# A change to a kernel

A Trainium2 kernel in raw Bass. Each change is traced through the code before it is run; then its result is given, and at the end why.

## The inputs

From the reference program:

~~~python
kernel_name = 'mk_xattn_ffn_d1_seqx_r4_750c02'
~~~

The reference program's inputs, by name, type and shape:

~~~text
x: float32 [16, 128, 512]
ctx_2048: float32 [16, 128, 512]
L0_xattn_w_in: float32 [384, 128]
L0_xattn_b_in: float32 [384]
L0_xattn_w_out: float32 [128, 128]
L0_xattn_b_out: float32 [128]
L0_xattn_w_ct: float32 [128, 128]
L0_xattn_b_ct: float32 [128]
L0_ffn_Wr: float32 [16, 512]
L0_ffn_bias: float32 [16]
L0_ffn_Wg: float32 [16, 512, 256]
L0_ffn_Wu: float32 [16, 512, 256]
L0_ffn_Wd: float32 [16, 256, 512]
L0_ffn_sWg: float32 [512, 256]
L0_ffn_sWu: float32 [512, 256]
L0_ffn_sWd: float32 [256, 512]
~~~

## The kernel

This version passes the check below. Parts that the changes do not touch are left out, as marked.

~~~python
from contextlib import ExitStack
import concourse.bass as bass
from concourse import mybir
F32 = mybir.dt.float32
BF16 = mybir.dt.bfloat16
FR = mybir.dt.float32r
I32 = mybir.dt.int32
ALU = mybir.AluOpType
ACT = mybir.ActivationFunctionType
AX = mybir.AxisListType
P = 128
SEQS, T = 16, 512
HEADS, D = 8, 16
LOCAL = 64
QB = T // P
EPS = 1e-5
EXPERTS, INNER = 16, 256
TOKENS = SEQS * P
GROUP = 64
SUB = P // GROUP
SLOTS = 2 * TOKENS // GROUP + EXPERTS - 1
BLOCKS = -(-SLOTS // SUB)
Q_PARTS = (0, 0, 1, 0, 1, 2)
K_PARTS = (0, 1, 0, 2, 1, 0)
STACK = 6 * D
UNITS = 2 * QB
RING = 4
WD_RING = 3
FIRST_UNIT, LAST_UNIT = -25, UNITS * (SEQS - 1) + 40
DRAIN, DRAINED = UNITS * (SEQS - 1) + 20, 6
MASKED = -1e38
C_ID, C_IOTA, C_REV, C_TILE, C_ONE, C_ROW1, C_SPARE, C_HALF, C_END = 0, 128, 256, 272, 304, 320, 321, 322, 323
B_ID, B_MASK, B_TRI, B_ONES, B_SEL, B_ZERO, B_END = 0, 128, 384, 512, 640, 896, 1152
W_Q, W_K, W_V, W_O, W_CT, W_R, W_BIAS, W_END = 0, 128, 256, 384, 640, 768, 832, 840
BQ, BK, BV0, BV1, BO, BCT, BR = range(W_BIAS, W_BIAS + 7)
TABLE = 5 * BLOCKS
class Turn:
    def __init__(self, first, trip, step):
        self.first, self.trip, self.step = first, trip, step
        self.n = first if isinstance(trip, int) and trip == 0 else trip * step + first
        self.buf = first % step
        self.round = trip + first // step
    def plus(self, d):
        return Turn(self.first + d, self.trip, self.step)
def after(eng, sem, count):
    if isinstance(count, int) and count <= 0:
        return
    eng.wait_ge(sem, count)
def at(unit, offset):
    n, rest = divmod(unit - offset, UNITS)
    return n if rest == 0 and 0 <= n < SEQS else None
def piece(unit, offset):
    n, j = divmod(unit - offset, UNITS)
    return (n, j) if 0 <= n < SEQS else None
# ... lines 55 to 57 left out
def xattn_moe_kernel(nc, x, ctx_in, const_f, const_b, w_small, w_gu, w_d, sw_gu, sw_d, out):
    es = ExitStack()
    with es:
        def sb(name, shape, dt=F32):
            return es.enter_context(nc.sbuf_tensor(name, shape, dt))
        def sem(name):
            return es.enter_context(nc.semaphore(name))
        xn_rows = nc.dram_tensor("xn_rows", (TOKENS, T), F32).ap()
        out_rows = out.rearrange("a p t -> (a p) t")
        X = sb("X", [P, SEQS, T])
# ... lines 68 to 71 left out
        cf = sb("cf", [P, C_END])
        cb = sb("cb", [P, B_END], BF16)
        logits = sb("logits", [P, SEQS, EXPERTS])
        swd = sb("swd", [P, 2, T])
        rows = sb("rows", [P, 3, T])
# ... lines 77 to 128 left out
        top = sb("top", [P, 2, SEQS])
        pick = sb("pick", [P, 2, SEQS])
        hot = sb("hot", [P, 2, SEQS, EXPERTS], BF16)
        tmp = sb("tmp", [P, SEQS, EXPERTS])
        member = sb("member", [P, SEQS, EXPERTS], BF16)
        count = sb("count", [P, 4, EXPERTS])
# ... lines 135 to 155 left out
        scratch = X[:, 0:4, :].rearrange("p a t -> p (a t)")
        hot_row = scratch[:, 0:512].bitcast(BF16).rearrange("p (q r) -> p q r", q=8)
        hot_col = scratch[:, 512:512 + 4 * TABLE].bitcast(BF16).rearrange("p (q g b) -> p q g b", q=8, g=5)
        before = scratch[:, 0:SLOTS * EXPERTS].rearrange("p (b e) -> p b e", b=SLOTS)
        table = scratch[:, 1500:1500 + TABLE]
        hot_block = scratch[:, 1750:1750 + 4 * BLOCKS].bitcast(BF16).rearrange("p (q b) -> p q b", q=8)
        bank = [es.enter_context(nc.psum_tensor(f"bank{i}", [P, 512], F32)) for i in range(8)]
# ... lines 163 to 168 left out
        max_in = [sem(f"max_in{i}") for i in range(RING)]
        xn_stored = [sem(f"xn_stored{i}") for i in range(3)]
        experts_in = sem("experts_in")
        rows_in = [sem(f"rows_in{i}") for i in range(2)]
        wd_in, wd_copied = sem("wd_in"), sem("wd_copied")
        y_stored = [sem(f"y_stored{i}") for i in range(2)]
        gathered = [sem(f"gathered{i}") for i in range(3)]
# ... lines 176 to 200 left out
        t_mm, t_ready, gu_mm, silu_ready, act_ready, at_mm, at_ready, dn_mm, y_ready = (
            sem(s) for s in ("t_mm", "t_ready", "gu_mm", "silu_ready", "act_ready", "at_mm", "at_ready",
                             "dn_mm", "y_ready"))
        route, shifted, exp_done = sem("route"), sem("shifted"), sem("exp_done")
        ranks_read, counts_read = sem("ranks_read"), sem("counts_read")
        half_ready = sem("half_ready")
        member_ready, rank_mm, hot_blocks, hot_ready, table_mm, tables_ready = (
            sem(s) for s in ("member_ready", "rank_mm", "hot_blocks", "hot_ready", "table_mm", "tables_ready"))
# ... lines 209 to 213 left out
        STACK_DMAS = 6 * 16
        DVE, PE, POOL, SP, SCALAR = (sem(f"passed_{e}") for e in ("dve", "pe", "pool", "sp", "scalar"))
# ... lines 216 to 307 left out
        def _(pool):
# ... lines 309 to 363 left out
            def step(U):
                if (n := at(U, -24)) is not None:
                    inverse_deviation(0, n, mom1, eps1, rstd1)
                    mean_shift(n)
                if (n := at(U, 30)) is not None:
                    gate(n)
                if (n := at(U, 7)) is not None:
                    split_max(n)
                if (n := at(U, 35)) is not None:
                    inverse_deviation(1, n, mom2, eps2, rstd2)
                if p := piece(U, 11):
                    cut_band(*p)
                if (n := at(U, -11)) is not None:
                    third_part(n, qres, qparts, q_p2, q_p3)
                if (n := at(U, -7)) is not None:
                    third_part(n, kres, kparts, k_p2, k_p3)
                if (n := at(U, 23)) is not None:
                    split_reciprocals(n)
                for b, unit in enumerate((-6, 2, 8, 9)):
                    if U == unit:
                        ones_rows(b)
            for U in range(FIRST_UNIT, LAST_UNIT + 1):
                step(U)
            pool.wait_ge(tables_ready, 1)
            def gather(j):
                if j < 2:
                    pool.wait_ge(t_mm, SEQS - 1 + j)
                elif j > 2:
                    pool.wait_ge(t_mm, SEQS + j - 2)
                nc.gpsimd.indirect_dma_start(
                    rows[:, j % 3, :], None, xn_rows[:, :],
                    bass.IndirectOffsetOnAxis(ap=gather_i[:, j:j + 1], axis=0),
                    bounds_check=TOKENS - 1, oob_is_err=True).then_inc(gathered[j % 3], 16)
            def add_group(j, g):
                seen = pool.value_load(order_i[0:1, SUB * j + g:SUB * j + g + 1], min_val=16, max_val=16 * BLOCKS)
                if g == 0:
                    pool.wait_ge(y_ready, SEQS + j + 1)
                    if j > 0:
                        stand(pool, POOL, added[(j - 1) % 2], seen)
# ... lines 403 to 411 left out
            AHEAD = 5
# ... lines 413 to 426 left out
        def _(pe):
# ... lines 428 to 539 left out
            def step(U):
                if p := piece(U, -1):
                    scores(*p, 0)
                if p := piece(U, 11):
                    shifted_scores(*p, 0)
                    shifted_scores(*p, 1)
                if p := piece(U, -1):
                    scores(*p, 1)
                if (p := piece(U, 14)) and p[1] % 2 == 0:
                    attend_values(p[0], p[1])
                    attend_values(p[0], p[1] + 1)
                if (n := at(U, 32)) is not None:
                    mix_channels(n)
                if (n := at(U, 8)) is not None:
                    turn_max(n)
                if (n := at(U, 1)) is not None:
                    project_v(n)
                if (n := at(U, 26)) is not None:
                    spread_reciprocals(n)
                if (n := at(U, -13)) is not None:
                    project_q(n)
                if (n := at(U, 28)) is not None:
                    project_out(n, 0)
                if (n := at(U, 29)) is not None:
                    project_out(n, 1)
                if (n := at(U, 38)) is not None:
                    turn_xn2(n)
                if (n := at(U, 39)) is not None:
                    router(n)
                if (n := at(U, -9)) is not None:
                    project_k(n)
                if U == DRAIN:
                    pe.wait_ge(rowmax, 2 * UNITS * SEQS)
                    pe.wait_ge(shared_in, 32)
                    turn_rows(Turn(0, 0, 2), True)
                if DRAIN < U <= DRAIN + 3 * DRAINED:
                    drain_shared(*divmod(U - DRAIN - 1, 3))
# ... lines 577 to 599 left out
                    last.then_inc(gu_mm, 1)
            tb, gb, ab, yb, rb = bank[0:2], bank[2:4], bank[4], bank[5:7], bank[7]
            def turn_rows(k, shared):
                if shared:
                    held = k.buf
                    pe.wait_ge(rows_in[held], 16 * (k.round + 1))
                else:
                    held = (k.n - SEQS) % 3
                    pe.wait_ge(gathered[held], 16 * ((k.n - SEQS) // 3 + 1))
                after(pe, t_ready, k.n - 1)
                for c in range(4):
                    last = nc.tensor.transpose(tb[k.buf][:, P * c:P * c + P], rows[:, held, P * c:P * c + P], ident)
                last.then_inc(t_mm, 1)
# ... lines 613 to 620 left out
            def first_expert(k):
                return pe.value_load(expert_i[0:1, bass.ds((k.n - SEQS) * SUB, 1)], min_val=0, max_val=EXPERTS - 1)
# ... lines 623 to 632 left out
            def turn_act(k):
                pe.wait_ge(act_ready, k.n + 1)
                after(pe, at_ready, k.n - 1)
                for c in range(2):
                    o = INNER * k.buf + P * c
                    last = nc.tensor.transpose(ab[:, o:o + P], act_in[:, k.buf, P * c:P * c + P], ident)
                last.then_inc(at_mm, 1)
            def down(k, out_bank=None):
                to = yb[k.buf] if out_bank is None else out_bank
                pe.wait_ge(at_ready, k.n + 1)
                after(pe, y_ready, k.n - 1)
                for c in range(2):
                    last = mm(to[:], actT[:, k.buf, c, :], swd[:, c, :], start=(c == 0), stop=(c == 1))
                last.then_inc(dn_mm, 1)
            def wd_place(k):
                return pe.value_load(place_i[0:1, (k.n - SEQS) * SUB:(k.n - SEQS) * SUB + 1], min_val=0,
                                     max_val=WD_RING - 1)
# ... lines 650 to 656 left out
                    last = mm(yb[k.buf][GROUP:P, :], actT[:, k.buf, c, GROUP:P], wd_half[:, c, :],
                              start=(c == 0), stop=(c == 1))
                last.then_inc(dn_mm, 1)
            def ranks():
                pe.wait_ge(member_ready, 1)
                tri, ones = cb[:, B_TRI:B_TRI + P], cb[:, B_ONES:B_ONES + P]
                m = member[:].rearrange("p n e -> p (n e)")
                mm(rb[:, 0:256], tri, m, start=True, stop=False)
                for t in range(SEQS - 1):
                    later = SEQS - 1 - t
                    last = mm(rb[:, 16 * (t + 1):256].rearrange("p (n e) -> p n e", e=EXPERTS), ones,
                              member[:, t:t + 1, :].to_broadcast([P, later, EXPERTS]),
                              start=False, stop=(later == 1))
                last.then_inc(rank_mm, 1)
            def counts():
                ones = cb[:, B_ONES:B_ONES + P]
                pe.wait_ge(ranks_read, 1)
                for t in range(SEQS):
                    last = mm(rb[:, 0:EXPERTS], ones, member[:, t, :], start=(t == 0), stop=(t == SEQS - 1))
                last.then_inc(rank_mm, 1)
                pe.wait_ge(counts_read, 1)
                mm(rb[:, 0:TABLE], ones, cb[:, B_ZERO:B_ZERO + TABLE], start=True,
                   stop=False).then_inc(table_mm, 1)
            def chunk(trip):
                pe.wait_ge(hot_ready, trip + 1)
                for q in range(8):
                    last = mm(rb[:, 0:TABLE], hot_row[:, q, :], hot_col[:, q, :, :].rearrange("p g b -> p (g b)"),
                              start=False, stop=False)
                last.then_inc(table_mm, 1)
            def tables():
                mm(rb[:, 0:TABLE], cb[:, B_ONES:B_ONES + P], cb[:, B_ZERO:B_ZERO + TABLE], start=False,
                   stop=True).then_inc(table_mm, 1)
            for U in range(FIRST_UNIT, LAST_UNIT + 1):
                step(U)
            pe.wait_ge(l_ready, SEQS)
            def pe_step(k):
                gate_up(k, k.plus(-1))
                turn_rows(k.plus(1), not (isinstance(k.n, int) and k.n == SEQS - 1))
                down(k.plus(-1))
            def routed_step(k, expert, place):
                routed_gate_up(k, expert)
                if k.n == SEQS:
                    down(k.plus(-1))
                else:
                    routed_down(k.plus(-1), place)
                place = wd_place(k)
                if k.n + 1 < SEQS + BLOCKS:
                    expert = first_expert(k.plus(1))
                turn_act(k)
                if k.n + 2 < SEQS + BLOCKS:
                    turn_rows(k.plus(2), False)
                return expert, place
            for k in range(DRAINED, 9):
                pe_step(Turn(k, 0, 2))
            ranks()
            pe_step(Turn(9, 0, 2))
            counts()
            for k in range(10, 12):
                pe_step(Turn(k, 0, 2))
            chunk(0)
            chunk(1)
            pe_step(Turn(12, 0, 2))
            chunk(2)
            chunk(3)
            tables()
            for k in range(13, 16):
                pe_step(Turn(k, 0, 2))
            turn_act(Turn(15, 0, 2))
            turn_rows(Turn(17, 0, 2), False)
            pe.wait_ge(experts_in, 16 * EXPERTS)
            pe.wait_ge(tables_ready, 1)
            expert = first_expert(Turn(SEQS, 0, 2))
            place = None
# ... lines 730 to 733 left out
        def _(act):
# ... lines 735 to 790 left out
            def step(U):
                if (n := at(U, 30)) is not None:
                    rectify(n)
                if (n := at(U, 39)) is not None:
                    xn2_out(n)
                if (n := at(U, -12)) is not None:
                    first_q(n)
                if (n := at(U, -11)) is not None:
                    second_q(n)
                if (n := at(U, -8)) is not None:
                    first_k(n)
                if (n := at(U, -7)) is not None:
                    second_k(n)
                if (n := at(U, 2)) is not None:
                    values_out(n)
                if (n := at(U, -21)) is not None:
                    normalise1(n)
                if (n := at(U, 21)) is not None:
                    copy_out(n, 0)
                    copy_out(n, 1)
                if p := piece(U, 11):
                    exponentials(*p)
                if U == DRAIN - 4:
                    for k in range(2):
                        act.wait_ge(xn_stored[k], 16)
                        load_rows(Turn(k, 0, 2))
                drain_shared(U - DRAIN)
            def drain_shared(i):
# ... lines 819 to 824 left out
                    rows_copy(Turn(0, 0, 2))
                if rest == 0 and 0 <= b < DRAINED:
                    rows_copy(Turn(b + 1, 0, 2))
                b, rest = divmod(i + 6, 3)
                if rest == 0 and 2 <= b <= DRAINED + 1:
                    act.wait_ge(xn_stored[b % 3], 16 * (b // 3 + 1))
                    load_rows(Turn(b, 0, 2))
                b, rest = divmod(i - 7, 3)
# ... lines 833 to 835 left out
            act.wait_ge(setup, 6)
            act.dma_start(out_rows[TOKENS:TOKENS + P, :], y_out[:, 1, :]).then_inc(spare_stored, 16)
            def load_rows(k):
                after(act, t_mm, k.n - 1)
                act.dma_start(rows[:, k.buf, :], xn_rows[bass.ds(k.n * P, P), :]).then_inc(rows_in[k.buf], 16)
            def rows_copy(k):
                act.wait_ge(t_mm, k.n + 1)
                after(act, gu_mm, k.n - 1)
                nc.scalar.copy(rowsT[:, k.buf, :, :].rearrange("p a b -> p (a b)"),
                               tb[k.buf][:]).then_inc(t_ready, 1)
# ... lines 846 to 850 left out
            def result(k):
                j = k.n - SEQS
                act.wait_ge(dn_mm, k.n + 1)
                if j < 2:
                    act.wait_ge(y_stored[j], 16 * (SEQS // 2))
                else:
                    act.wait_ge(added[j % 2], 32 * (j // 2))
                nc.scalar.activation(y_out[:, k.buf, :], yb[k.buf][:], ACT.Copy,
                                     scale=gate_of[:, j:j + 1]).then_inc(y_ready, 1)
            def silu(k):
                act.wait_ge(gu_mm, k.n + 1)
                after(act, at_mm, k.n - 1)
                nc.scalar.activation(act_in[:, k.buf, :], gb[k.buf][:, 0:INNER], ACT.Silu).then_inc(silu_ready, 1)
# ... lines 864 to 870 left out
            def step_experts(k, load, store):
                act_copy(k.plus(-1))
                rows_copy(k.plus(1))
                if load:
                    load_rows(k.plus(2))
                silu(k)
                if store:
                    store_shared(k.plus(-1))
            for b in range(3):
                act.wait_ge(xn_stored[b], 16 * len(range(b, SEQS - 1, 3)))
            for k in range(DRAINED, SEQS - 3):
                step_experts(Turn(k, 0, 2), True, True)
            act.wait_ge(xn_stored[(SEQS - 1) % 3], 16 * len(range((SEQS - 1) % 3, SEQS, 3)))
            step_experts(Turn(SEQS - 3, 0, 2), True, True)
            step_experts(Turn(14, 0, 2), False, True)
            def step_routed(k):
                silu(k)
                if k.n == SEQS:
# ... lines 889 to 917 left out
        def _(dve):
# ... lines 919 to 994 left out
            def step(U):
                if p := piece(U, -1):
                    maximum(*p, 0)
                if (n := at(U, 40)) is not None:
                    logits_out(n)
                if (n := at(U, -8)) is not None:
                    residue_k(n)
                if (n := at(U, 33)) is not None:
                    add_attention(n)
                if (n := at(U, 9)) is not None:
                    max_rows(n)
                if (n := at(U, 34)) is not None:
                    second_moments(n)
                if (n := at(U, 27)) is not None:
                    normalise_out(n)
                if (n := at(U, -12)) is not None:
                    residue_q(n)
                if (n := at(U, 36)) is not None:
                    normalise2(n)
                if (n := at(U, -25)) is not None:
                    first_moments(n)
                if (n := at(U, 23)) is not None:
                    reciprocals(n)
                if p := piece(U, -1):
                    maximum(*p, 1)
                drain_shared(U - DRAIN)
# ... lines 1021 to 1031 left out
            def link(ins):
                linked[0] += 1
                ins.then_inc(route, 1)
                dve.wait_ge(route, linked[0])
            def each(ap):
                return ap.unsqueeze(2).to_broadcast([P, SEQS, EXPERTS])
            def flat(ap):
                return ap.rearrange("p a b -> p (a b)")
            def routing_choice():
                rev = cf[:, C_REV:C_REV + EXPERTS].unsqueeze(1).to_broadcast([P, SEQS, EXPERTS])
                dve.wait_ge(l_ready, SEQS)
                link(v.tensor_reduce(pick[:, 0, :], logits[:], AX.X, ALU.max))
                v.tensor_tensor(logits[:], logits[:], each(pick[:, 0, :]), ALU.subtract).then_inc(shifted, 1)
                dve.wait_ge(exp_done, 1)
                link(v.tensor_reduce(pick[:, 0, :], logits[:], AX.X, ALU.add))
                link(v.reciprocal(pick[:, 1, :], pick[:, 0, :]))
                link(v.tensor_tensor(logits[:], logits[:], each(pick[:, 1, :]), ALU.mult))
                for k in range(2):
                    link(v.tensor_reduce(top[:, k, :], logits[:], AX.X, ALU.max))
                    link(v.tensor_tensor(tmp[:], logits[:], each(top[:, k, :]), ALU.is_equal))
                    link(v.tensor_tensor(tmp[:], tmp[:], rev, ALU.mult))
                    link(v.tensor_reduce(pick[:, k, :], tmp[:], AX.X, ALU.max))
                    link(v.tensor_tensor(hot[:, k, :, :], rev, each(pick[:, k, :]), ALU.is_equal))
                    if k == 0:
                        activate(Turn(DRAINED, 0, 2))
                    if k == 0:
                        link(v.scalar_tensor_tensor(flat(logits[:]), flat(hot[:, 0, :, :]), -2.0,
                                                    flat(logits[:]), ALU.mult, ALU.add))
                v.tensor_tensor(member[:], hot[:, 0, :, :], hot[:, 1, :, :], ALU.add).then_inc(member_ready, 1)
            def copy_ranks():
                dve.wait_ge(rank_mm, 1)
                v.tensor_copy(flat(tmp[:]), rb[:, 0:256]).then_inc(ranks_read, 1)
            def copy_counts():
                dve.wait_ge(ranks_read, 1)
                dve.wait_ge(rank_mm, 2)
                v.tensor_copy(count[:, 0, :], rb[:, 0:EXPERTS]).then_inc(counts_read, 1)
            def routing_gates():
                link(v.tensor_tensor(pick[:, 0, :], top[:, 0, :], top[:, 1, :], ALU.add))
                link(v.tensor_scalar(pick[:, 0, :], pick[:, 0, :], 1e-9, None, ALU.add))
                link(v.reciprocal(pick[:, 1, :], pick[:, 0, :]))
                link(v.tensor_tensor(top[:], top[:], pick[:, 1:2, :].to_broadcast([P, 2, SEQS]), ALU.mult))
                gates = flat(top[:])
                link(v.tensor_copy(gate_parts[:, 0, :], gates))
                link(v.tensor_tensor(gate_res[:], gates, gate_parts[:, 0, :], ALU.subtract))
                link(v.tensor_copy(gate_parts[:, 1, :], gate_res[:]))
                link(v.tensor_tensor(gate_parts[:, 2, :], gate_res[:], gate_parts[:, 1, :], ALU.subtract))
                v.tensor_copy(vals[:, :, 2:5], gate_parts[:].rearrange("p g q -> p q g"))
                v.tensor_copy(vals[:, :, 0:1], cf[:, C_TILE:C_TILE + 32].unsqueeze(2))
                link(v.tensor_copy(vals[:, :, 1:2],
                                   cf[:, C_ROW1:C_ROW1 + 1].unsqueeze(1).to_broadcast([P, 2 * SEQS, 1])))
            def routing_slots():
                dve.wait_ge(counts_read, 1)
                link(v.tensor_scalar(count_i[:], count[:, 0, :], float(GROUP - 1), None, ALU.add))
                link(v.tensor_scalar(count_i[:], count_i[:], GROUP.bit_length() - 1, None, ALU.arith_shift_right))
                link(v.tensor_copy(count[:, 1, :], count_i[:]))
                link(v.tensor_tensor_scan(count[:, 2, :], cf[:, C_ONE:C_ONE + EXPERTS], count[:, 1, :], 0.0,
                                          ALU.mult, ALU.add))
                link(v.tensor_tensor(count[:, 3, :], count[:, 2, :], count[:, 1, :], ALU.subtract))
                link(v.tensor_scalar(count[:, 3, :], count[:, 3, :], float(GROUP), None, ALU.mult))
                link(v.tensor_tensor(tmp[:], tmp[:],
                                     count[:, 3:4, :].to_broadcast([P, SEQS, EXPERTS]), ALU.add))
                for k in range(2):
                    link(v.tensor_tensor(logits[:], hot[:, k, :, :], tmp[:], ALU.mult))
                    link(v.tensor_reduce(small[:, 0, SEQS * k:SEQS * (k + 1)], logits[:], AX.X, ALU.add))
                link(v.tensor_copy(small_i[:, 0, :], small[:, 0, :]))
                link(v.tensor_scalar(small_i[:, 1, :], small_i[:, 0, :], 7, None, ALU.arith_shift_right))
                link(v.tensor_scalar(small_i[:, 0, :], small_i[:, 0, :], P - 1, None, ALU.bitwise_and))
                v.tensor_copy(small[:, 1, :], small_i[:, 1, :])
                link(v.tensor_copy(small[:, 2, :], small_i[:, 0, :]))
            def routing_blocks():
                link(v.tensor_tensor(before, cf[:, C_IOTA:C_IOTA + SLOTS].unsqueeze(2)
                                     .to_broadcast([P, SLOTS, EXPERTS]),
                                     count[:, 2:3, :].to_broadcast([P, SLOTS, EXPERTS]), ALU.is_ge))
                link(v.tensor_reduce(expert_of[:, 0:SLOTS], before, AX.X, ALU.add))
                if SLOTS < BLOCKS * SUB:
                    link(v.memset(expert_of[:, SLOTS:BLOCKS * SUB], float(EXPERTS - 1)))
                link(v.tensor_scalar(expert_of[:], expert_of[:], float(EXPERTS - 1), None, ALU.min))
                v.tensor_copy(expert_i[:], expert_of[:])
                v.tensor_scalar(need_i[:], expert_of[:], 16.0, 16.0, ALU.mult, ALU.add)
                v.tensor_scalar(last_i[:], count[:, 2, :], 1.0, None, ALU.add)
                link(v.tensor_scalar(place_i[:], expert_of[:], 11.0, None, ALU.mult))
                v.tensor_scalar(last_i[:], last_i[:], 1, None, ALU.arith_shift_right)
                link(v.tensor_scalar(place_i[:], place_i[:], 5, None, ALU.arith_shift_right))
                v.tensor_copy(count[:, 1, :], last_i[:])
                link(v.tensor_copy(order[:], place_i[:]))
                v.tensor_scalar(last_i[:], count[:, 1, :], float(SEQS), None, ALU.add)
                link(v.scalar_tensor_tensor(place_i[:], order[:], -float(WD_RING), expert_of[:], ALU.mult, ALU.add))
                place = cf[:, C_IOTA:C_IOTA + BLOCKS * SUB].rearrange("p (b s) -> p b s", s=SUB)
                order_2 = order[:].rearrange("p (b s) -> p b s", s=SUB)
                order_i2 = order_i[:].rearrange("p (b s) -> p b s", s=SUB)
                v.tensor_scalar(order_i2[:, :, 0:1], place[:, :, 0:1], 2.0, None, ALU.add)
                link(v.tensor_copy(order_i2[:, :, 1:2], place[:, :, 1:2]))
                link(v.tensor_scalar(order_i[:], order_i[:], 2, None, ALU.arith_shift_right))
                link(v.tensor_copy(order[:], order_i[:]))
                v.tensor_scalar(order_2[:, :, 0:1], order_2[:, :, 0:1], 2.0, -1.0, ALU.mult, ALU.add)
                link(v.tensor_scalar(order_2[:, :, 1:2], order_2[:, :, 1:2], 2.0, None, ALU.mult))
                link(v.tensor_tensor(expert_of[:, 0:BLOCKS * SUB - 1], expert_of[:, 1:BLOCKS * SUB],
                                     expert_of[:, 0:BLOCKS * SUB - 1], ALU.not_equal))
                link(v.tensor_tensor(order[:, 1:BLOCKS * SUB], order[:, 1:BLOCKS * SUB],
                                     expert_of[:, 0:BLOCKS * SUB - 1], ALU.mult))
                link(v.tensor_scalar(order[:], order[:], 1.0, 1.0, ALU.add, ALU.max))
                link(v.tensor_scalar(order_i[:], order[:], 16.0, None, ALU.mult))
            def routing_chunk(trip):
                dve.wait_ge(table_mm, trip + 1)
                rows_of = small[:, 2, :][:, bass.ds(trip * 8, 8)]
                blocks_of = small[:, 1, :][:, bass.ds(trip * 8, 8)]
                v.tensor_tensor(hot_row, cf[:, C_IOTA:C_IOTA + P].unsqueeze(1).to_broadcast([P, 8, P]),
                                rows_of.unsqueeze(2).to_broadcast([P, 8, P]), ALU.is_equal)
                v.tensor_tensor(hot_block, cf[:, C_IOTA:C_IOTA + BLOCKS].unsqueeze(1).to_broadcast([P, 8, BLOCKS]),
                                blocks_of.unsqueeze(2).to_broadcast([P, 8, BLOCKS]),
                                ALU.is_equal).then_inc(hot_blocks, 1)
                dve.wait_ge(hot_blocks, trip + 1)
                v.tensor_tensor(hot_col, hot_block.unsqueeze(2).to_broadcast([P, 8, 5, BLOCKS]),
                                vals[:, bass.ds(trip * 8, 8), :].unsqueeze(3).to_broadcast([P, 8, 5, BLOCKS]),
                                ALU.mult).then_inc(hot_ready, 1)
            def routing_tables():
                dve.wait_ge(table_mm, 6)
                link(v.tensor_copy(table, rb[:, 0:TABLE]))
                part = lambda g: table[:, g * BLOCKS:(g + 1) * BLOCKS]
                link(v.scalar_tensor_tensor(slot[:, 0, :], part(0), float(P), part(1), ALU.mult, ALU.add))
                link(v.tensor_scalar(slot[:, 1, :], slot[:, 0, :], 0.0, cf[:, C_SPARE:C_SPARE + 1],
                                     ALU.is_equal, ALU.mult))
                v.tensor_scalar(gather_i[:], slot[:, 0, :], -1.0, 0.0, ALU.add, ALU.max)
                v.scalar_tensor_tensor(scatter_i[:], slot[:, 0, :], -1.0, slot[:, 1, :], ALU.add, ALU.add)
                link(v.tensor_tensor(slot[:, 2, :], part(2), part(3), ALU.add))
                v.tensor_tensor(gate_of[:], slot[:, 2, :], part(4), ALU.add).then_inc(tables_ready, 1)
            def activate(k):
                dve.wait_ge(silu_ready, k.n + 1)
                v.tensor_tensor(act_in[:, k.buf, :], act_in[:, k.buf, :], gb[k.buf][:, INNER:2 * INNER],
                                ALU.mult).then_inc(act_ready, 1)
            def result(k, from_bank=None):
                bank_of = yb[k.buf] if from_bank is None else from_bank
                dve.wait_ge(dn_mm, k.n + 1)
                after(dve, y_stored[k.buf], 16 * k.round)
                v.tensor_tensor(y_out[:, k.buf, :], bank_of[:], seq(k.n), ALU.add).then_inc(y_ready, 1)
            def copy_half(k):
                e = dve.value_load(expert_i[0:1, bass.ds((k.n - SEQS) * SUB + 1, 1)], min_val=0, max_val=EXPERTS - 1)
                if k.n >= SEQS + 2:
                    dve.wait_ge(gu_mm, k.n - 1)
                else:
                    dve.wait_ge(experts_in, 16 * EXPERTS)
                v.tensor_copy(gu_half[:, k.buf, :], wgu[:, bass.ds(e * 2048, 2048)]).then_inc(half_ready, 1)
            def step_experts(k):
                activate(k)
                result(k.plus(-1))
            for U in range(FIRST_UNIT, LAST_UNIT + 1):
                step(U)
            routing_choice()
            result(Turn(DRAINED - 1, 0, 2))
            for k in range(DRAINED + 1, 9):
                step_experts(Turn(k, 0, 2))
            copy_ranks()
            step_experts(Turn(9, 0, 2))
            copy_counts()
            routing_gates()
            routing_slots()
            step_experts(Turn(10, 0, 2))
            routing_blocks()
            routing_chunk(0)
            step_experts(Turn(11, 0, 2))
            routing_chunk(1)
            routing_chunk(2)
            step_experts(Turn(12, 0, 2))
            routing_chunk(3)
            routing_tables()
            for k in range(13, 15):
                step_experts(Turn(k, 0, 2))
            dve.wait_ge(y_ready, SEQS - 4)
            dve.wait_ge(tables_ready, 1)
            copy_half(Turn(SEQS, 0, 2))
            step_experts(Turn(15, 0, 2))
            activate(Turn(SEQS, 0, 2))
            result(Turn(SEQS - 1, 0, 2))
            dve.wait_ge(y_ready, SEQS)
            copy_half(Turn(SEQS + 1, 0, 2))
            copy_half(Turn(SEQS + 2, 0, 2))
            for k in range(SEQS + 1, SEQS + BLOCKS):
                activate(Turn(k, 0, 2))
                if k + 2 < SEQS + BLOCKS:
# ... lines 1211 to 1232 left out
def kernel(**inputs):
# ... lines 1234 to 1265 left out
    args = [nc.dram_tensor(k, v.shape, mybir.dt.from_np(v.dtype), kind="ExternalInput").ap()
            for k, v in arrays.items()]
    out = nc.dram_tensor("out", (SEQS + 1, P, T), F32, kind="ExternalOutput").ap()
    xattn_moe_kernel(nc, *args, out)
    result = run_bass_kernel_spmd(nc, [arrays], core_ids=[0])
    return result.results[0]["out"][:SEQS]
~~~

## The check

Each version is built for the chip and then run in the instruction-level simulator with its race detector on. The run must end, and the outputs must be finite and agree with the reference within bounds. A version can fail by a data race, a semaphore race, a deadlock, NaN or inf, wrong values, a read of memory that it has not written, or a refusal by the build. The simulator fills memory that was never written with NaN and refuses most reads of bytes that still belong to an earlier tile.

## Change 1, to the kernel above

~~~diff
--- before.py
+++ after.py
@@ -34,6 +34,8 @@
 W_Q, W_K, W_V, W_O, W_CT, W_R, W_BIAS, W_END = 0, 128, 256, 384, 640, 768, 832, 840
 BQ, BK, BV0, BV1, BO, BCT, BR = range(W_BIAS, W_BIAS + 7)
 TABLE = 5 * BLOCKS
+AT_COUNT = SEQS * EXPERTS
+AT_TABLE = AT_COUNT + EXPERTS
 class Turn:
     def __init__(self, first, trip, step):
         self.first, self.trip, self.step = first, trip, step
@@ -156,7 +158,7 @@
         scratch = X[:, 0:4, :].rearrange("p a t -> p (a t)")
         hot_row = scratch[:, 0:512].bitcast(BF16).rearrange("p (q r) -> p q r", q=8)
         hot_col = scratch[:, 512:512 + 4 * TABLE].bitcast(BF16).rearrange("p (q g b) -> p q g b", q=8, g=5)
-        before = scratch[:, 0:SLOTS * EXPERTS].rearrange("p (b e) -> p b e", b=SLOTS)
+        before = X[:, 4:7, :].rearrange("p a t -> p (a t)")[:, 0:SLOTS * EXPERTS].rearrange("p (b e) -> p b e", b=SLOTS)
         table = scratch[:, 1500:1500 + TABLE]
         hot_block = scratch[:, 1750:1750 + 4 * BLOCKS].bitcast(BF16).rearrange("p (q b) -> p q b", q=8)
         bank = [es.enter_context(nc.psum_tensor(f"bank{i}", [P, 512], F32)) for i in range(8)]
@@ -169,7 +171,7 @@
         max_in = [sem(f"max_in{i}") for i in range(RING)]
         xn_stored = [sem(f"xn_stored{i}") for i in range(3)]
         experts_in = sem("experts_in")
-        rows_in = [sem(f"rows_in{i}") for i in range(2)]
+        rows_in = [sem(f"rows_in{i}") for i in range(3)]
         wd_in, wd_copied = sem("wd_in"), sem("wd_copied")
         y_stored = [sem(f"y_stored{i}") for i in range(2)]
         gathered = [sem(f"gathered{i}") for i in range(3)]
@@ -202,7 +204,6 @@
             sem(s) for s in ("t_mm", "t_ready", "gu_mm", "silu_ready", "act_ready", "at_mm", "at_ready",
                              "dn_mm", "y_ready"))
         route, shifted, exp_done = sem("route"), sem("shifted"), sem("exp_done")
-        ranks_read, counts_read = sem("ranks_read"), sem("counts_read")
         half_ready = sem("half_ready")
         member_ready, rank_mm, hot_blocks, hot_ready, table_mm, tables_ready = (
             sem(s) for s in ("member_ready", "rank_mm", "hot_blocks", "hot_ready", "table_mm", "tables_ready"))
@@ -386,14 +387,12 @@
                 step(U)
             pool.wait_ge(tables_ready, 1)
             def gather(j):
-                if j < 2:
-                    pool.wait_ge(t_mm, SEQS - 1 + j)
-                elif j > 2:
-                    pool.wait_ge(t_mm, SEQS + j - 2)
+                held = (SEQS + j) % 3
+                pool.wait_ge(t_mm, SEQS + j - 2)
                 nc.gpsimd.indirect_dma_start(
-                    rows[:, j % 3, :], None, xn_rows[:, :],
+                    rows[:, held, :], None, xn_rows[:, :],
                     bass.IndirectOffsetOnAxis(ap=gather_i[:, j:j + 1], axis=0),
-                    bounds_check=TOKENS - 1, oob_is_err=True).then_inc(gathered[j % 3], 16)
+                    bounds_check=TOKENS - 1, oob_is_err=True).then_inc(gathered[held], 16)
             def add_group(j, g):
                 seen = pool.value_load(order_i[0:1, SUB * j + g:SUB * j + g + 1], min_val=16, max_val=16 * BLOCKS)
                 if g == 0:
@@ -600,11 +599,10 @@
                     last.then_inc(gu_mm, 1)
             tb, gb, ab, yb, rb = bank[0:2], bank[2:4], bank[4], bank[5:7], bank[7]
             def turn_rows(k, shared):
+                held = k.n % 3
                 if shared:
-                    held = k.buf
-                    pe.wait_ge(rows_in[held], 16 * (k.round + 1))
+                    pe.wait_ge(rows_in[held], 16 * (k.n // 3 + 1))
                 else:
-                    held = (k.n - SEQS) % 3
                     pe.wait_ge(gathered[held], 16 * ((k.n - SEQS) // 3 + 1))
                 after(pe, t_ready, k.n - 1)
                 for c in range(4):
@@ -657,35 +655,24 @@
                     last = mm(yb[k.buf][GROUP:P, :], actT[:, k.buf, c, GROUP:P], wd_half[:, c, :],
                               start=(c == 0), stop=(c == 1))
                 last.then_inc(dn_mm, 1)
-            def ranks():
+            def ranks_and_counts():
                 pe.wait_ge(member_ready, 1)
                 tri, ones = cb[:, B_TRI:B_TRI + P], cb[:, B_ONES:B_ONES + P]
                 m = member[:].rearrange("p n e -> p (n e)")
-                mm(rb[:, 0:256], tri, m, start=True, stop=False)
+                mm(rb[:, 0:AT_COUNT], tri, m, start=True, stop=False)
                 for t in range(SEQS - 1):
                     later = SEQS - 1 - t
-                    last = mm(rb[:, 16 * (t + 1):256].rearrange("p (n e) -> p n e", e=EXPERTS), ones,
-                              member[:, t:t + 1, :].to_broadcast([P, later, EXPERTS]),
-                              start=False, stop=(later == 1))
+                    mm(rb[:, 16 * (t + 1):256].rearrange("p (n e) -> p n e", e=EXPERTS), ones,
+                       member[:, t:t + 1, :].to_broadcast([P, later, EXPERTS]), start=False, stop=(later == 1))
+                for t in range(SEQS):
+                    last = mm(rb[:, AT_COUNT:AT_TABLE], ones, member[:, t, :], start=(t == 0), stop=(t == SEQS - 1))
                 last.then_inc(rank_mm, 1)
-            def counts():
-                ones = cb[:, B_ONES:B_ONES + P]
-                pe.wait_ge(ranks_read, 1)
-                for t in range(SEQS):
-                    last = mm(rb[:, 0:EXPERTS], ones, member[:, t, :], start=(t == 0), stop=(t == SEQS - 1))
-                last.then_inc(rank_mm, 1)
-                pe.wait_ge(counts_read, 1)
-                mm(rb[:, 0:TABLE], ones, cb[:, B_ZERO:B_ZERO + TABLE], start=True,
-                   stop=False).then_inc(table_mm, 1)
             def chunk(trip):
                 pe.wait_ge(hot_ready, trip + 1)
                 for q in range(8):
-                    last = mm(rb[:, 0:TABLE], hot_row[:, q, :], hot_col[:, q, :, :].rearrange("p g b -> p (g b)"),
-                              start=False, stop=False)
+                    last = mm(rb[:, AT_TABLE:AT_TABLE + TABLE], hot_row[:, q, :], hot_col[:, q, :, :].rearrange("p g b -> p (g b)"),
+                              start=(trip == 0 and q == 0), stop=(trip == 3 and q == 7))
                 last.then_inc(table_mm, 1)
-            def tables():
-                mm(rb[:, 0:TABLE], cb[:, B_ONES:B_ONES + P], cb[:, B_ZERO:B_ZERO + TABLE], start=False,
-                   stop=True).then_inc(table_mm, 1)
             for U in range(FIRST_UNIT, LAST_UNIT + 1):
                 step(U)
             pe.wait_ge(l_ready, SEQS)
@@ -695,9 +682,7 @@
                 down(k.plus(-1))
             def routed_step(k, expert, place):
                 routed_gate_up(k, expert)
-                if k.n == SEQS:
-                    down(k.plus(-1))
-                else:
+                if k.n > SEQS:
                     routed_down(k.plus(-1), place)
                 place = wd_place(k)
                 if k.n + 1 < SEQS + BLOCKS:
@@ -706,23 +691,23 @@
                 if k.n + 2 < SEQS + BLOCKS:
                     turn_rows(k.plus(2), False)
                 return expert, place
-            for k in range(DRAINED, 9):
+            pe_step(Turn(DRAINED, 0, 2))
+            pe_step(Turn(DRAINED + 1, 0, 2))
+            ranks_and_counts()
+            pe_step(Turn(DRAINED + 2, 0, 2))
+            pe_step(Turn(DRAINED + 3, 0, 2))
+            chunk(0)
+            pe_step(Turn(DRAINED + 4, 0, 2))
+            chunk(1)
+            pe_step(Turn(DRAINED + 5, 0, 2))
+            chunk(2)
+            pe_step(Turn(DRAINED + 6, 0, 2))
+            chunk(3)
+            for k in range(DRAINED + 7, SEQS):
                 pe_step(Turn(k, 0, 2))
-            ranks()
-            pe_step(Turn(9, 0, 2))
-            counts()
-            for k in range(10, 12):
-                pe_step(Turn(k, 0, 2))
-            chunk(0)
-            chunk(1)
-            pe_step(Turn(12, 0, 2))
-            chunk(2)
-            chunk(3)
-            tables()
-            for k in range(13, 16):
-                pe_step(Turn(k, 0, 2))
-            turn_act(Turn(15, 0, 2))
-            turn_rows(Turn(17, 0, 2), False)
+            turn_act(Turn(SEQS - 1, 0, 2))
+            turn_rows(Turn(SEQS + 1, 0, 2), False)
+            down(Turn(SEQS - 1, 0, 2))
             pe.wait_ge(experts_in, 16 * EXPERTS)
             pe.wait_ge(tables_ready, 1)
             expert = first_expert(Turn(SEQS, 0, 2))
@@ -811,7 +796,7 @@
                 if p := piece(U, 11):
                     exponentials(*p)
                 if U == DRAIN - 4:
-                    for k in range(2):
+                    for k in range(3):
                         act.wait_ge(xn_stored[k], 16)
                         load_rows(Turn(k, 0, 2))
                 drain_shared(U - DRAIN)
@@ -825,8 +810,8 @@
                     rows_copy(Turn(0, 0, 2))
                 if rest == 0 and 0 <= b < DRAINED:
                     rows_copy(Turn(b + 1, 0, 2))
-                b, rest = divmod(i + 6, 3)
-                if rest == 0 and 2 <= b <= DRAINED + 1:
+                b, rest = divmod(i + 9, 3)
+                if rest == 0 and 3 <= b <= DRAINED + 2:
                     act.wait_ge(xn_stored[b % 3], 16 * (b // 3 + 1))
                     load_rows(Turn(b, 0, 2))
                 b, rest = divmod(i - 7, 3)
@@ -836,8 +821,8 @@
             act.wait_ge(setup, 6)
             act.dma_start(out_rows[TOKENS:TOKENS + P, :], y_out[:, 1, :]).then_inc(spare_stored, 16)
             def load_rows(k):
-                after(act, t_mm, k.n - 1)
-                act.dma_start(rows[:, k.buf, :], xn_rows[bass.ds(k.n * P, P), :]).then_inc(rows_in[k.buf], 16)
+                after(act, t_mm, k.n - 2)
+                act.dma_start(rows[:, k.n % 3, :], xn_rows[bass.ds(k.n * P, P), :]).then_inc(rows_in[k.n % 3], 16)
             def rows_copy(k):
                 act.wait_ge(t_mm, k.n + 1)
                 after(act, gu_mm, k.n - 1)
@@ -872,17 +857,18 @@
                 act_copy(k.plus(-1))
                 rows_copy(k.plus(1))
                 if load:
-                    load_rows(k.plus(2))
+                    load_rows(k.plus(3))
                 silu(k)
                 if store:
                     store_shared(k.plus(-1))
             for b in range(3):
                 act.wait_ge(xn_stored[b], 16 * len(range(b, SEQS - 1, 3)))
-            for k in range(DRAINED, SEQS - 3):
+            for k in range(DRAINED, SEQS - 4):
                 step_experts(Turn(k, 0, 2), True, True)
             act.wait_ge(xn_stored[(SEQS - 1) % 3], 16 * len(range((SEQS - 1) % 3, SEQS, 3)))
-            step_experts(Turn(SEQS - 3, 0, 2), True, True)
-            step_experts(Turn(14, 0, 2), False, True)
+            step_experts(Turn(SEQS - 4, 0, 2), True, True)
+            for k in range(SEQS - 3, SEQS - 1):
+                step_experts(Turn(k, 0, 2), False, True)
             def step_routed(k):
                 silu(k)
                 if k.n == SEQS:
@@ -1037,8 +1023,9 @@
                 return ap.unsqueeze(2).to_broadcast([P, SEQS, EXPERTS])
             def flat(ap):
                 return ap.rearrange("p a b -> p (a b)")
-            def routing_choice():
-                rev = cf[:, C_REV:C_REV + EXPERTS].unsqueeze(1).to_broadcast([P, SEQS, EXPERTS])
+            def rev():
+                return cf[:, C_REV:C_REV + EXPERTS].unsqueeze(1).to_broadcast([P, SEQS, EXPERTS])
+            def softmax():
                 dve.wait_ge(l_ready, SEQS)
                 link(v.tensor_reduce(pick[:, 0, :], logits[:], AX.X, ALU.max))
                 v.tensor_tensor(logits[:], logits[:], each(pick[:, 0, :]), ALU.subtract).then_inc(shifted, 1)
@@ -1046,25 +1033,21 @@
                 link(v.tensor_reduce(pick[:, 0, :], logits[:], AX.X, ALU.add))
                 link(v.reciprocal(pick[:, 1, :], pick[:, 0, :]))
                 link(v.tensor_tensor(logits[:], logits[:], each(pick[:, 1, :]), ALU.mult))
-                for k in range(2):
-                    link(v.tensor_reduce(top[:, k, :], logits[:], AX.X, ALU.max))
-                    link(v.tensor_tensor(tmp[:], logits[:], each(top[:, k, :]), ALU.is_equal))
-                    link(v.tensor_tensor(tmp[:], tmp[:], rev, ALU.mult))
-                    link(v.tensor_reduce(pick[:, k, :], tmp[:], AX.X, ALU.max))
-                    link(v.tensor_tensor(hot[:, k, :, :], rev, each(pick[:, k, :]), ALU.is_equal))
-                    if k == 0:
-                        activate(Turn(DRAINED, 0, 2))
-                    if k == 0:
-                        link(v.scalar_tensor_tensor(flat(logits[:]), flat(hot[:, 0, :, :]), -2.0,
-                                                    flat(logits[:]), ALU.mult, ALU.add))
+            def choice(k):
+                link(v.tensor_reduce(top[:, k, :], logits[:], AX.X, ALU.max))
+                link(v.tensor_tensor(tmp[:], logits[:], each(top[:, k, :]), ALU.is_equal))
+                link(v.tensor_tensor(tmp[:], tmp[:], rev(), ALU.mult))
+                link(v.tensor_reduce(pick[:, k, :], tmp[:], AX.X, ALU.max))
+                link(v.tensor_tensor(hot[:, k, :, :], rev(), each(pick[:, k, :]), ALU.is_equal))
+            def without_first():
+                link(v.scalar_tensor_tensor(flat(logits[:]), flat(hot[:, 0, :, :]), -2.0,
+                                            flat(logits[:]), ALU.mult, ALU.add))
+            def members():
                 v.tensor_tensor(member[:], hot[:, 0, :, :], hot[:, 1, :, :], ALU.add).then_inc(member_ready, 1)
-            def copy_ranks():
+            def copy_ranks_and_counts():
                 dve.wait_ge(rank_mm, 1)
-                v.tensor_copy(flat(tmp[:]), rb[:, 0:256]).then_inc(ranks_read, 1)
-            def copy_counts():
-                dve.wait_ge(ranks_read, 1)
-                dve.wait_ge(rank_mm, 2)
-                v.tensor_copy(count[:, 0, :], rb[:, 0:EXPERTS]).then_inc(counts_read, 1)
+                v.tensor_copy(count[:, 0, :], rb[:, AT_COUNT:AT_TABLE])
+                link(v.tensor_copy(flat(tmp[:]), rb[:, 0:AT_COUNT]))
             def routing_gates():
                 link(v.tensor_tensor(pick[:, 0, :], top[:, 0, :], top[:, 1, :], ALU.add))
                 link(v.tensor_scalar(pick[:, 0, :], pick[:, 0, :], 1e-9, None, ALU.add))
@@ -1079,8 +1062,7 @@
                 v.tensor_copy(vals[:, :, 0:1], cf[:, C_TILE:C_TILE + 32].unsqueeze(2))
                 link(v.tensor_copy(vals[:, :, 1:2],
                                    cf[:, C_ROW1:C_ROW1 + 1].unsqueeze(1).to_broadcast([P, 2 * SEQS, 1])))
-            def routing_slots():
-                dve.wait_ge(counts_read, 1)
+            def expert_starts():
                 link(v.tensor_scalar(count_i[:], count[:, 0, :], float(GROUP - 1), None, ALU.add))
                 link(v.tensor_scalar(count_i[:], count_i[:], GROUP.bit_length() - 1, None, ALU.arith_shift_right))
                 link(v.tensor_copy(count[:, 1, :], count_i[:]))
@@ -1090,6 +1072,7 @@
                 link(v.tensor_scalar(count[:, 3, :], count[:, 3, :], float(GROUP), None, ALU.mult))
                 link(v.tensor_tensor(tmp[:], tmp[:],
                                      count[:, 3:4, :].to_broadcast([P, SEQS, EXPERTS]), ALU.add))
+            def slots():
                 for k in range(2):
                     link(v.tensor_tensor(logits[:], hot[:, k, :, :], tmp[:], ALU.mult))
                     link(v.tensor_reduce(small[:, 0, SEQS * k:SEQS * (k + 1)], logits[:], AX.X, ALU.add))
@@ -1098,7 +1081,7 @@
                 link(v.tensor_scalar(small_i[:, 0, :], small_i[:, 0, :], P - 1, None, ALU.bitwise_and))
                 v.tensor_copy(small[:, 1, :], small_i[:, 1, :])
                 link(v.tensor_copy(small[:, 2, :], small_i[:, 0, :]))
-            def routing_blocks():
+            def group_experts():
                 link(v.tensor_tensor(before, cf[:, C_IOTA:C_IOTA + SLOTS].unsqueeze(2)
                                      .to_broadcast([P, SLOTS, EXPERTS]),
                                      count[:, 2:3, :].to_broadcast([P, SLOTS, EXPERTS]), ALU.is_ge))
@@ -1109,6 +1092,7 @@
                 v.tensor_copy(expert_i[:], expert_of[:])
                 v.tensor_scalar(need_i[:], expert_of[:], 16.0, 16.0, ALU.mult, ALU.add)
                 v.tensor_scalar(last_i[:], count[:, 2, :], 1.0, None, ALU.add)
+            def places_and_orders():
                 link(v.tensor_scalar(place_i[:], expert_of[:], 11.0, None, ALU.mult))
                 v.tensor_scalar(last_i[:], last_i[:], 1, None, ALU.arith_shift_right)
                 link(v.tensor_scalar(place_i[:], place_i[:], 5, None, ALU.arith_shift_right))
@@ -1132,7 +1116,7 @@
                 link(v.tensor_scalar(order[:], order[:], 1.0, 1.0, ALU.add, ALU.max))
                 link(v.tensor_scalar(order_i[:], order[:], 16.0, None, ALU.mult))
             def routing_chunk(trip):
-                dve.wait_ge(table_mm, trip + 1)
+                after(dve, table_mm, trip)
                 rows_of = small[:, 2, :][:, bass.ds(trip * 8, 8)]
                 blocks_of = small[:, 1, :][:, bass.ds(trip * 8, 8)]
                 v.tensor_tensor(hot_row, cf[:, C_IOTA:C_IOTA + P].unsqueeze(1).to_broadcast([P, 8, P]),
@@ -1145,8 +1129,8 @@
                                 vals[:, bass.ds(trip * 8, 8), :].unsqueeze(3).to_broadcast([P, 8, 5, BLOCKS]),
                                 ALU.mult).then_inc(hot_ready, 1)
             def routing_tables():
-                dve.wait_ge(table_mm, 6)
-                link(v.tensor_copy(table, rb[:, 0:TABLE]))
+                dve.wait_ge(table_mm, 4)
+                link(v.tensor_copy(table, rb[:, AT_TABLE:AT_TABLE + TABLE]))
                 part = lambda g: table[:, g * BLOCKS:(g + 1) * BLOCKS]
                 link(v.scalar_tensor_tensor(slot[:, 0, :], part(0), float(P), part(1), ALU.mult, ALU.add))
                 link(v.tensor_scalar(slot[:, 1, :], slot[:, 0, :], 0.0, cf[:, C_SPARE:C_SPARE + 1],
@@ -1176,34 +1160,48 @@
                 result(k.plus(-1))
             for U in range(FIRST_UNIT, LAST_UNIT + 1):
                 step(U)
-            routing_choice()
+            softmax()
+            choice(0)
+            activate(Turn(DRAINED, 0, 2))
+            without_first()
             result(Turn(DRAINED - 1, 0, 2))
-            for k in range(DRAINED + 1, 9):
-                step_experts(Turn(k, 0, 2))
-            copy_ranks()
-            step_experts(Turn(9, 0, 2))
-            copy_counts()
+            choice(1)
+            members()
+            activate(Turn(DRAINED + 1, 0, 2))
             routing_gates()
-            routing_slots()
-            step_experts(Turn(10, 0, 2))
-            routing_blocks()
+            result(Turn(DRAINED, 0, 2))
+            copy_ranks_and_counts()
+            expert_starts()
+            activate(Turn(DRAINED + 2, 0, 2))
+            result(Turn(DRAINED + 1, 0, 2))
+            slots()
             routing_chunk(0)
-            step_experts(Turn(11, 0, 2))
+            activate(Turn(DRAINED + 3, 0, 2))
+            result(Turn(DRAINED + 2, 0, 2))
             routing_chunk(1)
+            activate(Turn(DRAINED + 4, 0, 2))
+            result(Turn(DRAINED + 3, 0, 2))
             routing_chunk(2)
-            step_experts(Turn(12, 0, 2))
+            group_experts()
+            activate(Turn(DRAINED + 5, 0, 2))
+            result(Turn(DRAINED + 4, 0, 2))
             routing_chunk(3)
+            activate(Turn(DRAINED + 6, 0, 2))
+            result(Turn(DRAINED + 5, 0, 2))
+            places_and_orders()
             routing_tables()
-            for k in range(13, 15):
-                step_experts(Turn(k, 0, 2))
-            dve.wait_ge(y_ready, SEQS - 4)
-            dve.wait_ge(tables_ready, 1)
-            copy_half(Turn(SEQS, 0, 2))
-            step_experts(Turn(15, 0, 2))
-            activate(Turn(SEQS, 0, 2))
+            activate(Turn(DRAINED + 7, 0, 2))
+            result(Turn(DRAINED + 6, 0, 2))
+            for k in range(DRAINED + 8, SEQS):
+                activate(Turn(k, 0, 2))
+                result(Turn(k - 1, 0, 2))
+                if k == SEQS - 2:
+                    dve.wait_ge(y_ready, SEQS - 4)
+                    copy_half(Turn(SEQS, 0, 2))
             result(Turn(SEQS - 1, 0, 2))
             dve.wait_ge(y_ready, SEQS)
             copy_half(Turn(SEQS + 1, 0, 2))
+            activate(Turn(SEQS, 0, 2))
             copy_half(Turn(SEQS + 2, 0, 2))
             for k in range(SEQS + 1, SEQS + BLOCKS):
                 activate(Turn(k, 0, 2))
~~~

### Trace

1. The hunks, in order.
- `AT_COUNT` = 256, `AT_TABLE` = 272. SLOTS = 79, BLOCKS = 40, TABLE = 200.
- `before` moves to `X[:, 4:7]`.
- `rows_in` grows to three semaphores.
- `ranks_read` and `counts_read` are removed.
- `gather(j)` uses slot `(16+j)%3` and waits `t_mm >= 14+j`.
- `turn_rows` uses slot `k.n % 3`.
- Ranks, counts and table share `rb` (bank 7) at 0:256, 256:272 and 272:472. The zeroing matmul and `tables` go.
- `down(15)` moves ahead of the routed steps. The PE order changes.
- ACT loads rows three ahead.
- The DVE routing is split and interleaved anew. The `table_mm` counts drop, and the `tables_ready` wait before `copy_half(16)` goes.

2. Shared loads. Is every row tile loaded once, into a free slot?
- Unit `DRAIN - 4` loads 0, 1, 2. The drain loads b = 3 at i = 0 up to b = 8 at i = 15. `step_experts` k = 6..12 loads 9..15, and k = 13, 14 load nothing.
- Load n waits `t_mm >= n-2`, which turn n-3 of the same slot produces.
- Load 3 needs `t_mm >= 1`, from `turn_rows(0)` at U == DRAIN. Load 15 (k = 12) needs 13, after `rows_copy(13)` waited for 14, and it follows the wait `xn_stored[0] >= 96`.
- PE waits `rows_in[1] >= 16` for n = 1, `>= 48` for n = 7, and `rows_in[0] >= 96` for n = 15, the sixth load of slot 0.
- Each slot has one DMA in flight, so each count is unambiguous.

3. Gathers. Does a gather overwrite an unread slot?
- j = 0 takes slot 1 after `t_mm >= 14` (turn 13, slot 1). j = 2 takes slot 0 after 16 (turn 15). j = 39 takes slot 1 after 53 (turn 52, slot 1).
- PE waits `gathered[1] >= 16` at n = 16, `gathered[0] >= 16` at n = 18, `gathered[1] >= 32` at n = 19, and `16*14` at n = 55. Slot 1 receives j = 0, 3, …, 39, fourteen gathers, which matches.

4. Bank 7. Do three groups in one bank spoil each other?
- 472 columns fit within 512.
- The Trainium skill, "PSUM — Partial Sum Buffer", states that a first matmul clears the written-bits of the whole bank but not the data. It also states that matmuls complete in program order.
- The rank group ends with `stop=(later == 1)` before the count group's `start=(t == 0)`, and no later matmul adds to 0:256. The ranks stay readable.
- The count group ends before `chunk(0)`. Its first matmul has `start=True` over 272:472 on all 128 partitions, and the other 31 accumulate with no start between them. The removed zeroing is thereby replaced.
- Collisions: DVE reads after `rank_mm >= 1`, carried by the last count matmul. `chunk(0)` waits `hot_ready >= 1`, raised after `link(v.tensor_copy(flat(tmp[:]), ...))`. The table copy waits `table_mm >= 4`, and exactly four increments exist.

5. Waits that went with the removed blocks.
- `counts_read` guarded the read of `count[:, 0, :]`. That copy is now unlinked, and the linked `tmp` copy follows it before `expert_starts`. The same PSUM page calls the Vector queue strict FIFO, so that `route` wait stands between writer and reader.
- `routing_chunk(0)` no longer waits `table_mm`. No PE read of `hot_row` precedes it, and `before` no longer overlaps it.
- Trips 1 to 3 wait `table_mm >= trip`, which covers PE's reads of `hot_row` and `hot_col`. Through `hot_ready` it also covers the read of `hot_block`.
- `copy_half(16)` loads `expert_i`, written unlinked in `group_experts`. The links of `places_and_orders` and the `y_ready >= 12` wait come between.

6. `before`. It needs 1264 of 1536 elements. Does it destroy unread residual rows 4 to 6?
- `result(4)` belongs to the drain. `result(5)` and `result(6)` come before `copy_ranks_and_counts`, whose link precedes `group_experts`.
- The `is_ge` writes all 1264 elements before the linked reduce reads them.
- The definition of `seq` and any other views of `X` are left out.

7. DVE data order.
- `without_first` reads the linked `hot[:, 0]`. `routing_gates` reads `top` after `choice(1)` and fills `vals` before chunk 0.
- `slots` reads `tmp` after the last link of `expert_starts`.
- `last_i` is written unlinked, and `link(place_i ...)` precedes its shift.
- `tables_ready` still follows `group_experts` and `places_and_orders`, so its waiters find `expert_i`, `place_i` and `order_i` written.

8. Is there a cycle between PE and DVE in steps 6 to 13? `pe_step(k)` needs at most `activate(k-1)` and `y_ready >= k-2`.
- `activate(6)` and `result(5)` need `pe_step(6)`. `members` follows with no further PE need.
- `activate(7)` and `result(6)` need `pe_step(7)`, then PE runs the ranks and `rank_mm` = 1.
- `routing_chunk(0)` precedes `activate(9)`. `chunk(0)` follows `pe_step(9)`, which needs only `activate(8)`.
- `routing_chunk(1)` waits for `chunk(0)`, chunk 2 for `chunk(1)` after `pe_step(10)`, and chunk 3 for `chunk(2)` after `pe_step(11)`.
- `routing_tables` waits for `chunk(3)` after `pe_step(12)`, which needs `activate(11)`, already issued.
- Every wait points backwards.

9. The hand-over at 15 and 16.
- `pe_step(15)` turns tile 16 and needs gather 0, which needs `tables_ready` and `t_mm >= 14`. Both come earlier.
- `turn_rows(17)` needs gather 1 (`t_mm >= 15`) and `t_ready >= 16`, from `rows_copy(15)` in ACT step 14.
- `result(15)` waits `dn_mm >= 16` and `y_stored[1] >= 112`, from `store_shared(13)` in step 14.
- `down(15)` now precedes `routed_gate_up(16)`, and DVE runs `result(15)` before `activate(16)`. The two orders agree.
- `down(15)` waits `at_ready >= 16`. A cycle would form only if ACT placed `act_copy(15)` after `silu(16)`. The rest of `step_routed` and ACT's step 15 are left out, so the printed lines show no such cycle.
- `copy_half(17)` waits `y_ready >= 16` and `experts_in`. `copy_half(18)` waits `gu_mm >= 17`, already implied by `activate(16)`.
- `dn_mm` keeps one increment per tile, because `routed_step(16)` now skips its down.

10. Build. Semaphores fall by one and no buffer grows. Every printed `Turn` has trip 0, so `k.n % 3` is an integer. The new DVE copies each take one PSUM input.

11. Weighing. No printed line yields a fault. The riskiest new access is the read of ranks at `rb[:, 0:AT_COUNT]` after the count group's start in the same bank. It is closed by `stop=(later == 1)` coming first and by `dve.wait_ge(rank_mm, 1)`. The remaining risks are a deadlock at `down(15)` through ACT's unprinted order, and after that an unprinted use of `X[:, 4:7]` or `rows[:, 2]`. The forecast is that the version passes.

Verdict before the run: it passes the check (chance of passing: 69 in 100).

### Result

The version passed the check. It also gave the right result on a Trainium2 chip.

## Why change 1 passed

A near version failed with a data race:

~~~text
PsumBankConflict: PSUM bank conflict (core 0): DVE READ(bank7) and the earlier PE WRITE(bank7) both use PSUM bank 7, partitions 0-31, and nothing orders them: the earlier instruction is PE instruction #1988 and engine DVE is only synchronized with PE instructions through #1987.
Prior Instruction I-6256 :  PE Matmult out=[dt.float32@bank7_set+272:[[512, 128], [1, 200]]] in=[dt.bfloat16@cb_set+896:[[1152, 128], [1, 200]], dt.bfloat16@cb_set+512:[[1152, 128], [1, 128]]] start_tensor_calc=True stop_tensor_calc=False tile_size=(128, 128) tile_position=(0, 0)  update:S[table_mm]++1
[cut]
~~~

From that version to this one (the hunks that bear on the fault; one other is left out):

~~~diff
--- before.py
+++ after.py
@@ -668,15 +668,10 @@
                     last = mm(rb[:, AT_COUNT:AT_TABLE], ones, member[:, t, :], start=(t == 0), stop=(t == SEQS - 1))
                 last.then_inc(rank_mm, 1)
-                mm(rb[:, AT_TABLE:AT_TABLE + TABLE], ones, cb[:, B_ZERO:B_ZERO + TABLE], start=True,
-                   stop=False).then_inc(table_mm, 1)
             def chunk(trip):
                 pe.wait_ge(hot_ready, trip + 1)
                 for q in range(8):
                     last = mm(rb[:, AT_TABLE:AT_TABLE + TABLE], hot_row[:, q, :], hot_col[:, q, :, :].rearrange("p g b -> p (g b)"),
-                              start=False, stop=False)
+                              start=(trip == 0 and q == 0), stop=(trip == 3 and q == 7))
                 last.then_inc(table_mm, 1)
-            def tables():
-                mm(rb[:, AT_TABLE:AT_TABLE + TABLE], cb[:, B_ONES:B_ONES + P], cb[:, B_ZERO:B_ZERO + TABLE], start=False,
-                   stop=True).then_inc(table_mm, 1)
             for U in range(FIRST_UNIT, LAST_UNIT + 1):
                 step(U)
@@ -709,5 +704,4 @@
             pe_step(Turn(DRAINED + 6, 0, 2))
             chunk(3)
-            tables()
             for k in range(DRAINED + 7, SEQS):
                 pe_step(Turn(k, 0, 2))
@@ -1123,5 +1117,5 @@
                 link(v.tensor_scalar(order_i[:], order[:], 16.0, None, ALU.mult))
             def routing_chunk(trip):
-                dve.wait_ge(table_mm, trip + 1)
+                after(dve, table_mm, trip)
                 rows_of = small[:, 2, :][:, bass.ds(trip * 8, 8)]
                 blocks_of = small[:, 1, :][:, bass.ds(trip * 8, 8)]
@@ -1136,5 +1130,5 @@
                                 ALU.mult).then_inc(hot_ready, 1)
             def routing_tables():
-                dve.wait_ge(table_mm, 6)
+                dve.wait_ge(table_mm, 4)
                 link(v.tensor_copy(table, rb[:, AT_TABLE:AT_TABLE + TABLE]))
                 part = lambda g: table[:, g * BLOCKS:(g + 1) * BLOCKS]
~~~

The place most likely to break was bank 7, which the change makes hold ranks, counts and table at once. The deciding rule, which the message applies to bank 7, partitions 0-31, and which the Trainium skill, "PSUM — Partial Sum Buffer", states in full: two engines collide on one bank and 32-partition quadrant even at disjoint columns, unless a semaphore orders them.

The near version kept the zeroing matmul into 272:472, I-6256 (`update:S[table_mm]++1`), directly after `last.then_inc(rank_mm, 1)`. DVE's `dve.wait_ge(rank_mm, 1)` covers PE only through #1987, so the zeroing write #1988 was unordered with a DVE read of bank 7, likely the count copy in `copy_ranks_and_counts`; the printed message does not name the reader. In the original kernel the zeroing matmul, then into `rb[:, 0:TABLE]`, stood behind `pe.wait_ge(counts_read, 1)`, a wait both versions remove.

This version drops that matmul and opens the table group with `start=(trip == 0 and q == 0)`. The next write to `rb` is then in `chunk(0)`, behind `pe.wait_ge(hot_ready, trip + 1)`. DVE raises `hot_ready` only after `link(v.tensor_copy(flat(tmp[:]), rb[:, 0:AT_COUNT]))`, the later of its two copies. With the zeroing matmul and `tables` gone, `table_mm` gets four increments instead of six, matched by `after(dve, table_mm, trip)` and `dve.wait_ge(table_mm, 4)`. The separate chip run also gave the right result.

The trace in hindsight. The forecast was right. Step 4 decided it: `chunk(0)` waits on `hot_ready`, raised after the linked copy out of `rb`. Step 11 ranked the written-bits question as riskiest, while the near version shows the live danger was that bank collision.

Step 6 rested on the left-out `seq` and on the drain's `result(4)`; step 8 took the needs of `pe_step(k)` from the left-out `gate_up`; step 9 rested on ACT's unprinted order around `down(15)`. The run ended without a race report, which settles the doubts of step 11 for the simulator: no deadlock at `down(15)`, no reported clash on `X[:, 4:7]` or `rows[:, 2]`.

To carry over. When a change packs several results into column ranges of one PSUM bank and removes the semaphores between them, find the first matmul into that bank after the increment the reader waits on, and check that a wait orders it behind the reader's last copy. Disjoint columns give no protection within a bank and quadrant.
